# A change to a kernel

A Trainium2 kernel in raw Bass. Each change is traced through the code before it is run; then its result is given, and at the end why.

## The inputs

From the reference program:

~~~python
kernel_name = 'mk_xattn_ffn_d4_seqx_r8_f1ecb8'
~~~

The reference program's inputs, by name, type and shape:

~~~text
x: float32 [16, 64, 512]
ctx_4096: float32 [16, 64, 512]
L0_xattn_Wq: float32 [64, 64]
L0_xattn_bq: float32 [64]
L0_xattn_Wk: float32 [64, 64]
L0_xattn_bk: float32 [64]
L0_xattn_Wv: float32 [64, 64]
L0_xattn_bv: float32 [64]
L0_xattn_Wo: float32 [64, 64]
L0_xattn_bo: float32 [64]
L0_ffn_w_gate: float32 [256, 512]
L0_ffn_s_wgate: float32 [256]
L0_ffn_w_up: float32 [256, 512]
L0_ffn_s_wup: float32 [256]
L0_ffn_w_down: float32 [512, 256]
L0_ffn_s_wdown: float32 [512]
L0_ffn_inv_gate: float32 [512]
L0_ffn_inv_up: float32 [512]
L0_ffn_inv_inter: float32 [256]
L1_xattn_Wq: float32 [512, 4096]
L1_xattn_Wk: float32 [512, 1024]
L1_xattn_Wv: float32 [512, 1024]
L1_xattn_Wo: float32 [4096, 512]
L1_xattn_q_norm_w: float32 [128]
L1_xattn_k_norm_w: float32 [128]
L1_ffn_weight: float32 [512, 512]
L1_ffn_bias: float32 [512]
L2_xattn_Wq: float32 [512, 512]
L2_xattn_Wk: float32 [512, 128]
L2_xattn_Wv: float32 [512, 128]
L2_xattn_Wo: float32 [512, 512]
L2_ffn_A: float32 [64, 16, 512]
L2_ffn_B: float32 [64, 512, 16]
L2_ffn_Wr: float32 [64, 512]
L3_xattn_Wq: float32 [1536, 512]
L3_xattn_Wk: float32 [384, 512]
L3_xattn_Wv: float32 [384, 512]
L3_xattn_Wo: float32 [512, 1536]
L3_ffn_weight_q3: int32 [8192, 32]
L3_ffn_weight_ranges: float16 [8192, 2]
L3_ffn_bias: float16 [512]
~~~

## The kernel

This version passes the check below. Parts that the changes do not touch are left out, as marked.

~~~python
from contextlib import ExitStack
import numpy as np
import concourse.bass as bass
from concourse import mybir
F32 = mybir.dt.float32
F32R = mybir.dt.float32r
BF16 = mybir.dt.bfloat16
F16 = mybir.dt.float16
I32 = mybir.dt.int32
ALU = mybir.AluOpType
ACT = mybir.ActivationFunctionType
AX = mybir.AxisListType.X
ADD, SUB, MUL, MAX, MIN = ALU.add, ALU.subtract, ALU.mult, ALU.max, ALU.min
NT = 8
MAGIC = 12582912.0
K5 = 0.5 * MAGIC
NEG = -3.0e38
EXPO = 0x7F800000
BIG = 31448
def view(ap, offset, dims):
    return bass.AP(tensor=ap.tensor, offset=ap.offset + offset, ap=[list(ap.ap[0])] + [list(d) for d in dims])
def bc(ap, n):
    return ap.unsqueeze(2).broadcast_to([ap.shape[0], ap.shape[1], n])
def bcm(ap, n):
    return ap.unsqueeze(1).broadcast_to([ap.shape[0], n, ap.shape[1]])
def pipeline(starts, stages, first=()):
    at = {s: i for i, s in enumerate(starts)}
    ks = sorted(reversed(range(len(stages))), key=lambda k: stages[k][0] not in first)
    for step in range(starts[-1] + len(stages)):
        out = []
        for k in ks:
            name, on = stages[k]
            u = at.get(step - k)
            if u is not None:
                i = on(u)
                if i is not None:
                    out.append((name, i))
        yield out
def every(u):
    return u
def stage_order():
    order = []
    def run(steps, *pipes):
        n = 0
        while steps is None or n < steps:
            for k, p in enumerate(pipes):
                got = next(p, None)
                if got is None:
                    if k == 0 and steps is None:
                        return
                else:
                    order.extend(got)
            n += 1
    def tile_end(u):
        return u // 4 if u % 4 == 3 else None
    l0 = ["l0_norm", "l0_rows", "l0_project", "l0_scores", "l0_sum", "l0_turn", "l0_weigh", "l0_out"]
    f0 = ["f0_stats", "f0_norm", "f0_quant", "f0_quant_u", "f0_turn", "f0_gate", "f0_silu", "f0_quant2", "f0_turn2",
          "f0_down", "l1_stats", "l1_rows", "l1_turn"]
# ... lines 59 to 68 stand in the diff
    f2 = ["f2_stats", "f2_rows", "f2_turn", "f2_a", "f2_h", "f2_b", "f2_o", "l3_stats", "l3_rows", "l3_turn"]
    def early_odd(u):
        return odd(u) if u < 8 else None
    pipe2 = pipeline(range(16), [("l2_q", early_odd)] + [(s, every) for s in l2[1:6]] + [("l2_c", odd)]
                     + [(s, odd) for s in f2], ("l2_z",))
    pipe_kv = pipeline([0, 2, 4, 6, 7, 8, 9, 10], [("l3_kv", every)])
# ... lines 75 to 77 left out
    f3 = ["f3_stats", "f3_rows", "f3_turn", "f3_mm"]
    pipe3 = pipeline(range(4 * NT), [(s, every) for s in l3] + [(s, end3) for s in f3], ("l3_z",))
# ... lines 80 to 88 stand in the diff
    run(16 + 6 - 8, pipe2)
    order.append(("l3_begin", 0))
    run(None, pipe2, pipe_kv)
    run(None, pipe_kv)
    order.append(("l3_main", 0))
    run(None, pipe3)
    order.append(("end", 0))
# ... lines 96 to 101 stand in the diff
        return [("S", (0, 1))]
    if stage == "l0_turn":
        return [("T", (3,))]
    if stage == "l0_weigh":
        return [(0, (4, 5)), (1, (4, 5))]
    if stage == "l0_out":
        return [("o", (6, 7))]
    if stage == "f0_turn":
        return [("g", (6, 7)), ("u", (6, 7))]
    if stage in ("f0_gate", "f0_turn2", "f0_down", "l1_turn"):
# ... lines 112 to 116 left out
    if stage in ("l1_s", "l1_t", "l1_v"):
# ... lines 118 to 120 left out
    if stage in ("f1_turn", "f1_mm", "l2_turn", "f3_turn", "f3_mm"):
# ... lines 122 to 127 left out
    if stage in ("l2_a", "l2_v", "l2_c", "f2_turn", "f2_a", "f2_o", "l3_turn"):
# ... lines 129 to 133 left out
    if stage in ("f2_h", "f2_b"):
# ... lines 135 to 140 left out
    if stage in ("l3_a", "l3_t", "l3_v"):
# ... lines 142 to 151 left out
        self.bank, self.n = bank, n
def psum_table():
    rings, fillings, table = {}, [0] * 8, {}
    for stage, i in ORDER:
# ... lines 156 to 161 left out
PSUM = psum_table()
def layer_norms():
    stats, rows = {}, {}
    for stage, i in ORDER:
# ... lines 166 to 171 left out
        elif stage in ("f0_norm", "f1_norm") or stage.endswith("_rows") and stage != "l0_rows":
# ... lines 173 to 179 left out
class Gate:
    def __init__(self, e, own):
        self.e, self.own, self.n, self.met = e, own, 0, {}
    def wait_ge(self, sem, value):
        if value > self.met.get(sem.name, 0):
            self.e.wait_ge(sem, value)
            self.met[sem.name] = value
    def mark(self, ins):
        self.n += 1
        ins.then_inc(self.own, 1)
class PoolGate(Gate):
    def __init__(self, e, own):
        super().__init__(e, own)
        self.last, self.sent = None, {}
    def to(self, sem):
        self.sent[sem.name] = self.sent.get(sem.name, 0) + 1
        self.last = sem, self.sent[sem.name]
        return sem, 1
class Signals:
    pass
def build_program(nc, d, out):
    ctx = ExitStack()
    with ctx:
        def sb(name, shape, dt=F32):
            return ctx.enter_context(nc.sbuf_tensor(name, shape, dt))
        def sem(name):
            return ctx.enter_context(nc.semaphore(name))
        S = Signals()
        full = [sem(f"bank{b}_full") for b in range(8)]
        free = [sem(f"bank{b}_free") for b in range(8)]
        for use in PSUM.values():
            use.full, use.free = full[use.bank], free[use.bank]
# ... lines 212 to 218 stand in the diff
                                        sem("f0_q_inter"))
        S.x0f, S.cth, S.ctl = sem("f0_x"), sem("ctx_high"), sem("ctx_low")
        S.xh, S.ss, S.v, S.rr = sem("x_high"), sem("l1_squares"), sem("l1_v"), sem("l1_rms")
        S.wkh, S.wkl, S.w2h, S.w2l = sem("w1_high"), sem("w1_low"), sem("w2kv_high"), sem("w2kv_low")
        S.w3h, S.w3l, S.w3kh, S.w3kl = sem("w3_high"), sem("w3_low"), sem("w3kv_high"), sem("w3kv_low")
        S.f3h, S.f3l = sem("f3_high"), sem("f3_low")
        S.wqh, S.wql, S.woh, S.wol = sem("wq_high"), sem("wq_low"), sem("wo_high"), sem("wo_low")
        S.m, S.r, S.pn, S.oh = sem("att_max"), sem("att_reciprocal"), sem("att_probs"), sem("att_out_high")
        S.mx4, S.xb = sem("mxfp4"), sem("x_bias")
        S.kx, S.e2, S.r2, S.p2 = sem("l2_k_masked"), sem("l2_exp"), sem("l2_reciprocal"), sem("l2_probs")
        S.nm, S.g2, S.w3f = sem("f2_max"), sem("f2_exp"), sem("f3_weight")
        D = Signals()
        D.x = [sem(f"d_row{t}") for t in range(NT)]
        D.cn = [sem(f"d_cn{k}") for k in range(2)]
        D.ident, D.nw, D.w0, D.f0, D.ct = sem("d_ident"), sem("d_nw"), sem("d_w0"), sem("d_f0"), sem("d_ct")
        D.wq1, D.wo1, D.kv1, D.w2q, D.mk = sem("d_wq1"), sem("d_wo1"), sem("d_kv1"), sem("d_w2q"), sem("d_masks")
        D.f1, D.x2, D.wb, D.w2o, D.f2, D.x3 = (sem("d_f1"), sem("d_x2"), sem("d_wb"), sem("d_w2o"), sem("d_f2"),
                                               sem("d_x3"))
        D.wo3, D.w3, D.f3, D.out = sem("d_wo3"), sem("d_w3"), sem("d_f3"), sem("d_out")
        banks = [ctx.enter_context(nc.psum_tensor(f"pb{i}", [128, 1024], F32)) for i in range(4)]
        def bank(use):
            return banks[use.bank // 2][:, 512 * (use.bank % 2):512 * (use.bank % 2) + 512]
        X = sb("X", [128, NT, 512])
# ... lines 242 to 281 left out
        def carve(lo, hi):
            pos = [lo]
            def al(n, dt=F32):
                k = n if dt in (F32, I32) else (n + 1) // 2
                a = big[:, pos[0]:pos[0] + k]
                pos[0] += k
                assert pos[0] <= hi <= BIG, (pos[0], hi)
                return a if dt == F32 else a.bitcast(dt)
            return al
        def slots(al, n, size, dt=F32):
            return [al(size, dt) for _ in range(n)]
# ... lines 293 to 302 left out
        def ctx_rows(part, c, half):
            return view(part, c * 2048 + half * 1024, [[256, 4], [192, 2], [1, 64]])
        def three(xh, xl, yh, yl):
            return (xh, yh), (xh, yl), (xl, yh)
        def q2_rows(b, rp):
            lo = (b % 2 * 2 + rp) * 2048 + b // 2 * 256 + 64
# ... lines 309 to 315 stand in the diff
        wq0, wk0, wv0 = al(128), al(128), al(128)
# ... lines 317 to 324 stand in the diff
        g0, u0, e0, it0 = al(256), al(256), al(256), al(256, BF16)
        mg = al(1)
        qiT, xi0 = g0, e0
        al = carve(R0 + 22788, RW)
# ... lines 329 to 331 left out
        al = carve(RW, BIG)
        wq1, w1 = al(2048), al(1024)
        wo1 = [big[:, R1 + 2048:R1 + 4096]] + [big[:, RF:RF + 2048]] * 7
        al = carve(R0, R1)
# ... lines 336 to 339 left out
        al = carve(RF + 2048, R0 + 27288)
# ... lines 341 to 345 left out
        al = carve(RW, BIG)
        w2q, w2kv = al(2048).rearrange("p (c r n) -> p c r n", c=4, r=4), al(1024)
        al = carve(RF, RF + 520)
        M4, km = al(512), al(8)
        al = carve(R0, R0 + 9784)
# ... lines 351 to 353 left out
        al = carve(R0 + 12384, R0 + 17504)
        w2o = al(2048).rearrange("p (r n) -> p r n", r=4)
        K2, V2 = al(1024), al(2048)
        al = carve(R0 + 9784, R0 + 12384)
# ... lines 358 to 361 left out
        al = carve(RF + 520, RW)
        wa = quarters(al(4096))
        wb = al(4096).rearrange("p (j n) -> p j n", j=8)
        al = carve(R0, R0 + 8192)
# ... lines 366 to 371 left out
        al = carve(R0 + 28256, RW)
        m3, z3, r3 = slots(al, 2, 4), slots(al, 2, 4), slots(al, 2, 4)
        al = carve(RW, BIG)
# ... lines 375 to 403 left out
        def tensor_program(pe):
# ... lines 405 to 422 left out
            def turn_b(p, q):
                on.wait_ge(p.free, p.n)
                pb16 = bank(p).bitcast(BF16)
# ... lines 426 to 438 stand in the diff
                    on.wait_ge(d_cn, n_cn)
                    on.wait_ge(p.free, p.n)
                    pe.matmul(bank(p), wk0, cn[:, 8:520], start=True, stop=True).then_inc(p.full, 1)
                p = PSUM["l0_project", u, "v"]
                C_ = CP[u % 3]
                on.wait_ge(S.cp, 2 * u + 2)
                on.wait_ge(p.free, p.n)
# ... lines 446 to 461 stand in the diff
                p = PSUM["l0_turn", u, "T"]
                on.wait_ge(S.pn0, u + 1)
                on.wait_ge(D.ident, 16)
                on.wait_ge(p.free, p.n)
                for i in range(4):
                    a = pe.transpose(bank(p)[:, i * 128:i * 128 + 128], em[u % 3][:, i * 128:i * 128 + 128], ident[:, :])
                a.then_inc(p.full, 1)
            def l0_weigh(u):
# ... lines 470 to 485 stand in the diff
                    pa = PSUM["l0_weigh", u, k]
                    on.wait_ge(pa.free, pa.n + 1)
# ... lines 488 to 494 stand in the diff
                on.wait_ge(S.qg, t + 1)
                turn_ints(PSUM["f0_turn", t, "g"], xg0, 4)
                on.wait_ge(S.qu, t + 1)
                turn_ints(PSUM["f0_turn", t, "u"], xu0, 4)
            def f0_gate(t):
                p = PSUM["f0_gate", t, "p"]
# ... lines 501 to 509 left out
            def f0_turn2(t):
                on.wait_ge(S.qi, t + 1)
                turn_ints(PSUM["f0_turn2", t, "p"], xi0, 2)
            def f0_down(t):
# ... lines 514 to 519 left out
            def l1_a(i):
# ... lines 521 to 536 left out
                for s in range(2):
                    n = 0
                    for c in range(4):
                        for x, y in three(CXh, CXl, wkh, wkl):
                            a = pe.matmul(bank(p)[:, s * 256:s * 256 + 256], kv_rows(x, c, 2 * t + s),
                                          y[:, 256 * c:256 * c + 256], start=(n == 0), stop=(n == 11),
                                          skip_group_check=True)
# ... lines 544 to 795 left out
            def f3_mm(t):
# ... lines 797 to 801 left out
                for c in range(4):
                    for x, y in three(CXh, CXl, w3fh, w3fl):
                        a = pe.matmul(bank(p), x_rows(x, c, t), y[:, 512 * c:512 * c + 512],
# ... lines 805 to 812 stand in the diff
                      l3_v=l3_v, l3_c=l3_c, f3_mm=f3_mm)
            for stage, i in ORDER:
                if stage in do:
                    do[stage](i)
                elif stage in ("l1_turn", "l2_turn", "f2_turn", "l3_turn", "f3_turn"):
                    turn(stage[:2], i)
        def vector_program(v):
# ... lines 820 to 837 left out
            def rows(kind, t):
# ... lines 839 to 852 left out
                v.tensor_scalar(dst, X[:, t, :], mv[:, n % 4, 0:1], rs[:, n % 4, :], SUB, MUL).then_inc(S.xn, 1)
            def add_x(t, p):
                on.wait_ge(p.full, p.n + 1)
                v.tensor_tensor(X[:, t, :], X[:, t, :], bank(p), ADD).then_inc(p.free, 1)
            def quantise(x, am, sc, rr_, done):
# ... lines 858 to 865 left out
                v.tensor_scalar(x, x, MAGIC - 127.0, MAGIC + 127.0, MAX, MIN).then_inc(done, 1)
            def turn(kind, t):
# ... lines 868 to 875 left out
                v.tensor_tensor(x_tile(CXl, t), quarters(bank(p)), x_tile(CXh, t).bitcast(F32), SUB).then_inc(p.free, 1)
            def low_parts(lo, hi, raw, hd, n, high, low, s, first=0):
                for j in range(first, n):
                    c = slice(512 * j, 512 * j + 512)
                    on.wait_ge(high, n * s + j + 1)
                    v.tensor_tensor(lo[0:hd, c], raw[0:hd, c], hi[0:hd, c].bitcast(F32), SUB).then_inc(low, 1)
            def mxfp4(src, n):
                am, s_ = am4[n % 2], s4[n % 2]
                s3 = src.rearrange("p (g n) -> p g n", g=16)
# ... lines 885 to 909 left out
                v.scalar_tensor_tensor(q4[n % 2].rearrange("p (g n) -> p g n", g=16), bc(top, 32), -1.0, r3_,
                                       MUL, MAX).then_inc(S.mx4, 1)
            def begin(_):
                on.wait_ge(D.ident, 16)
                v.tensor_copy(identb[:, :], ident[:, :]).then_inc(S.zero, 1)
                v.memset(CPt[0], 0.0).then_inc(S.zero, 1)
                v.memset(CPt[1], 0.0).then_inc(S.zero, 1)
# ... lines 917 to 967 stand in the diff
                on.wait_ge(S.dve, on.n)
                on.wait_ge(S.pn0, u - 1)
                v.reciprocal(rc0[u % 2], su0[u % 2]).then_inc(S.rc0, 1)
# ... lines 971 to 976 stand in the diff
                s_ = s0[t % 6]
                on.wait_ge(S.mg, 2 * t + 1)
                quantise(xg0, s_[:, 0:1], s_[:, 1:2], s_[:, 2:3], S.qg)
            def f0_quant_u(t):
# ... lines 981 to 983 left out
            def f0_gate(t):
# ... lines 985 to 991 left out
                v.scalar_tensor_tensor(g0, bank(p)[:, 0:256], s_[:, 1:2], sgw, MUL, MUL).then_inc(S.sg, 1)
                v.scalar_tensor_tensor(u0, bank(p)[:, 256:512], s_[:, 4:5], suw, MUL, MUL).then_inc(p.free, 1)
            def f0_silu(t):
# ... lines 995 to 1006 left out
                v.tensor_scalar(it0, e0, -10.0, 10.0, MAX, MIN).then_inc(S.it, 1)
# ... lines 1008 to 1011 left out
            def f0_down(t):
# ... lines 1013 to 1019 left out
                v.scalar_tensor_tensor(xg0, bank(p), s_[:, 7:8], sdw, MUL, MUL).then_inc(p.free, 1)
# ... lines 1021 to 1036 left out
            def l1_n(i):
# ... lines 1038 to 1111 left out
            def l2_s(b):
                for rp in range(2):
                    n, p = 2 * b + rp, PSUM["l2_s", b, rp]
                    p3 = bank(p).rearrange("p (g k) -> p g k", g=8)
# ... lines 1116 to 1141 left out
            def f2_a(t):
# ... lines 1143 to 1151 left out
                v.tensor_scalar(nm_[:, 0:1], ma[:, 0:1], -1.0, None, MUL).then_inc(S.nm, 1)
# ... lines 1153 to 1169 left out
            def f2_h(t):
# ... lines 1171 to 1174 left out
                for n in range(2):
                    p = PSUM["f2_h", t, n]
                    on.wait_ge(p.full, p.n + 1)
                    v.tensor_tensor(hg[:, n * 512:n * 512 + 512].rearrange("p (g k) -> p g k", g=32),
                                    bank(p).rearrange("p (g k) -> p g k", g=32),
                                    bc(g5[t % 2][:, 32 * n:32 * n + 32], 16), MUL).then_inc(p.free, 1)
# ... lines 1181 to 1206 left out
            def l3_c(i):
# ... lines 1208 to 1211 left out
                if 8 <= i < 16 and i % 2 == 0:
                    j = (i - 8) // 2
                    on.wait_ge(S.f3h, j + 1)
                    c = slice(512 * j, 512 * j + 512)
                    v.tensor_tensor(w3fl[:, c], w3f[:, c], w3fh[:, c].bitcast(F32), SUB).then_inc(S.f3l, 1)
            def f3_mm(t):
                on.wait_ge(S.xb, 8 + t + 1)
# ... lines 1219 to 1226 stand in the diff
                      f2_o=f2_o, l3_begin=l3_begin, l3_kv=l3_kv, l3_main=l3_main, l3_q=l3_q, l3_a=l3_a, l3_z=l3_z, l3_v=l3_v, l3_c=l3_c, f3_mm=f3_mm)
            for stage, i in ORDER:
                if stage in do:
                    do[stage](i)
                elif (stage[:2], i) in SPLIT and stage.endswith("_turn"):
                    turn(stage[:2], i)
                elif stage == "f0_norm":
# ... lines 1234 to 1238 left out
        def scalar_program(a):
            on = Gate(a, S.act)
            def turn(kind, t):
# ... lines 1242 to 1245 left out
                if (kind, t) in SPLIT:
                    a.copy(x_tile(CXh, t), quarters(bank(p))).then_inc(S.xh, 1)
                else:
                    a.copy(x_tile(LT, t), quarters(bank(p))).then_inc(p.free, 1)
            def high_parts(hi, raw, hd, n, loaded, n_loaded, high):
                on.wait_ge(loaded, n_loaded)
                for j in range(n):
                    c = slice(512 * j, 512 * j + 512)
# ... lines 1254 to 1272 stand in the diff
                on.wait_ge(S.zero, 5)
                if t >= 2:
                    s = PSUM["l0_scores", 4 * t - 5, "S"]
                    on.wait_ge(s.full, s.n + 1)
                for s in range(2):
                    y = a.activation(K0[t % 2][64 * s:64 * s + 64, s, 8:520], bank(k)[64 * s:64 * s + 64, :],
# ... lines 1279 to 1285 stand in the diff
                on.wait_ge(p.full, p.n + 1)
                if u >= 2:
                    w = PSUM["l0_weigh", u - 2, 1]
                    on.wait_ge(w.full, w.n + 1)
                a.copy(PT0[u % 2], bank(p)).then_inc(p.free, 1)
            def l0_weigh(u):
                if u >= 2:
                    o = PSUM["l0_out", u - 2, "o"]
                    on.wait_ge(o.full, o.n + 1)
                for h in range(2):
                    p = PSUM["l0_weigh", u, h]
                    on.wait_ge(p.full, p.n + 1)
                    a.copy(AV[u % 2][:, h * 512:h * 512 + 512], bank(p)).then_inc(p.free, 1)
            def l0_out(u):
                if 8 <= u < 16:
                    c, half = divmod(u - 8, 2)
                    on.wait_ge(D.ct, 128)
                    a.copy(ctx_rows(CXh, c, half), ctx_rows(cT, c, half)).then_inc(S.cth, 1)
# ... lines 1304 to 1307 left out
            def f0_turn(t):
# ... lines 1309 to 1313 left out
            def f0_gate(t):
# ... lines 1315 to 1317 left out
            def f0_turn2(t):
# ... lines 1319 to 1509 left out
            def l3_c(i):
# ... lines 1511 to 1515 left out
                if 8 <= i < 16 and i % 2 == 0:
# ... lines 1517 to 1519 left out
                    a.copy(w3fh[:, 512 * j:512 * j + 512], w3f[:, 512 * j:512 * j + 512]).then_inc(S.f3h, 1)
            do = dict(begin=begin, l0_project=l0_project, l0_scores=l0_scores, l0_turn=l0_turn, l0_weigh=l0_weigh,
                      f0_turn=f0_turn, f0_gate=f0_gate, f0_turn2=f0_turn2, l0_out=l0_out, l1_begin=l1_begin, l1_a=l1_a,
# ... lines 1523 to 1530 left out
        def pool_program(g):
            on = PoolGate(g, S.pool)
            def stats(kind, t):
                n = STATS[kind, t]
                on.wait_ge(S.mv, n + 1)
                on.wait_ge(*on.last)
                g.tensor_scalar(ve[:, n % 4, :], mv[:, n % 4, 1:2], 1e-5, None, ADD).then_inc(*on.to(S.pool))
                on.wait_ge(S.zp, 1)
                on.wait_ge(*on.last)
                if n >= 4:
                    on.wait_ge(S.xn, ROWS[STATS_AT[n - 4]] + 1)
                on.wait_ge(*on.last)
                g.tensor_tensor(rs[:, n % 4, :], ve[:, n % 4, :], half[:, 0:1], ALU.pow).then_inc(*on.to(S.rstd))
            def begin(_):
                g.dma_start(qw, d["qw"]).then_inc(D.nw, 16)
                g.dma_start(kw, d["kw"]).then_inc(D.nw, 16)
                g.memset(half[:, :], -0.5).then_inc(*on.to(S.zp))
                for b in CP:
                    on.wait_ge(*on.last)
                    g.memset(b, 0.0).then_inc(*on.to(S.zp))
            def l0_norm(u):
# ... lines 1552 to 1557 left out
                on.wait_ge(S.zp, 4)
                if u >= 3:
                    p = PSUM["l0_project", u - 3, "v"]
                    on.wait_ge(p.full, p.n + 1)
                for s in range(2):
# ... lines 1563 to 1577 stand in the diff
                on.wait_ge(*on.last)
                g.tensor_tensor(e3, e3, bc(rc0[u % 2], 32), MUL).then_inc(*on.to(S.pn0))
            def f0_norm(t):
                on.wait_ge(S.xn, ROWS["f0", t] + 1)
                on.wait_ge(D.f0, 144)
                if t:
                    turned = PSUM["f0_turn", t - 1, "g"]
                    on.wait_ge(turned.full, turned.n + 1)
                on.wait_ge(S.x0f, t - 1)
                on.wait_ge(*on.last)
                g.tensor_tensor(xg0, xb0, ig, MUL).then_inc(*on.to(S.mg))
# ... lines 1589 to 1591 left out
                on.wait_ge(*on.last)
                g.tensor_tensor(xu0, xb0, iu, MUL).then_inc(*on.to(S.mg))
            def f0_silu(t):
# ... lines 1595 to 1598 left out
                on.wait_ge(*on.last)
                g.tensor_tensor(xi0, it0, ii, MUL).then_inc(*on.to(S.mi))
            def f0_down(t):
                p = PSUM["f0_down", t, "p"]
                on.wait_ge(p.free, p.n + 1)
                on.wait_ge(*on.last)
                g.tensor_tensor(X[:, t, :], X[:, t, :], xg0, ADD).then_inc(*on.to(S.x0f))
            def l0_out(u):
                if 8 <= u < 16:
                    c, half = divmod(u - 8, 2)
                    on.wait_ge(S.cth, u - 7)
                    on.wait_ge(*on.last)
                    g.tensor_tensor(ctx_rows(CXl, c, half), ctx_rows(cT, c, half),
                                    ctx_rows(CXh, c, half).bitcast(F32), SUB).then_inc(*on.to(S.ctl))
            def l1_a(i):
                on.wait_ge(S.ss, i + 1)
                on.wait_ge(*on.last)
                g.tensor_scalar(ss[i % 2][:, 0:6], ss[i % 2][:, 0:6], 1.0 / 128, 1e-6, MUL, ADD).then_inc(*on.to(S.pool))
# ... lines 1617 to 1619 left out
                on.wait_ge(*on.last)
                g.tensor_tensor(rr[i % 2][:, 0:6], ss[i % 2][:, 0:6], half[:, 0:6], ALU.pow).then_inc(*on.to(S.rr))
            def probs(j, e_, r):
                on.wait_ge(S.r, j + 1)
                on.wait_ge(*on.last)
                g.tensor_tensor(quarters(e_), quarters(e_), bc(r[j % 2], 128), MUL).then_inc(*on.to(S.pn))
            def l1_z(i):
                probs(i, E1[i % 2], r1)
            def f1_quant(t):
                on.wait_ge(S.mx4, 4 + t + 1)
                on.wait_ge(D.f1, 32)
                on.wait_ge(*on.last)
                g.tensor_tensor(X[:, t, :], X[:, t, :], b4, ADD).then_inc(*on.to(S.xb))
            def l2_a(b):
# ... lines 1634 to 1639 left out
                on.wait_ge(*on.last)
                g.tensor_tensor(KX[b % 2].rearrange("p (g k) -> p g k", g=8), bcm(K2[:, b * 64:b * 64 + 64], 8),
                                bc(km, 64), MUL).then_inc(*on.to(S.kx))
            def l2_z(b):
                for rp in range(2):
                    n = 2 * b + rp
                    s3 = sm[n % 6].rearrange("p (g k) -> p g k", g=8)
                    on.wait_ge(S.r2, n + 1)
                    on.wait_ge(*on.last)
                    g.tensor_tensor(s3, s3, bc(r2[n % 2], 64), MUL).then_inc(*on.to(S.p2))
            def l3_z(i):
                probs(64 + i, E3[i % 2], r3)
            def l3_c(i):
                if i < 8 and i % 2 == 0:
                    c = slice(256 * i, 256 * i + 512)
                    on.wait_ge(D.f3, 288)
                    on.wait_ge(*on.last)
                    g.tensor_copy(w3f[:, c], q3[:, c]).then_inc(*on.to(S.pool))
                    on.wait_ge(*on.last)
                    g.tensor_scalar(w3f[:, c], w3f[:, c], 1.0 / 7.0, None, MUL).then_inc(*on.to(S.pool))
                    on.wait_ge(*on.last)
                    g.tensor_tensor(rg.rearrange("p (t w n) -> p t w n", t=2, w=2), range_rows(mx, i // 2), range_rows(mn, i // 2),
                                    SUB).then_inc(*on.to(S.pool))
                    on.wait_ge(*on.last)
                    g.tensor_tensor(w3f[:, c], w3f[:, c], rg, MUL).then_inc(*on.to(S.pool))
                    on.wait_ge(*on.last)
                    w4_ = w3f[:, c].rearrange("p (t w n) -> p t w n", t=2, w=2)
                    g.tensor_tensor(w4_, w4_, range_rows(mn, i // 2), ADD).then_inc(*on.to(S.w3f))
                if i == 8:
                    on.wait_ge(D.f3, 288)
                    on.wait_ge(*on.last)
                    g.tensor_copy(b3, b3h).then_inc(*on.to(S.w3f))
            def f3_mm(t):
                turned, x = PSUM["f3_turn", t, "p"], PSUM["l3_c", 24 + t, "p"]
                on.wait_ge(x.free, x.n + 1)
                on.wait_ge(S.w3f, 5)
# ... lines 1676 to 1682 stand in the diff
                if stage in do:
                    do[stage](i)
                elif stage.endswith("_stats"):
                    stats(stage[:2], i)
        def sync_program(s):
# ... lines 1688 to 1690 left out
            def load_cn(t):
                cn, d_cn, _ = cn_place(t)
                load(cn[:, 8:520], d["cn"][:, t], d_cn)
            def begin(_):
                load(X[:, 0, :], d["x"][0], D.x[0])
                load(ident[:, :], d["ident"], D.ident)
                on.wait_ge(S.zero, 3)
                load_cn(0)
                load(X[:, 1, :], d["x"][1], D.x[1])
                load_cn(1)
                for t in range(2, NT):
                    load(X[:, t, :], d["x"][t], D.x[t])
                for dst, name in ((wg, "wg"), (wu, "wu"), (wd, "wd"), (ig, "ig"), (iu, "iu"), (ii, "ii"), (sgw, "sgw"),
                                  (suw, "suw"), (sdw, "sdw")):
                    load(dst, d[name], D.f0)
                for c in range(4):
                    for k in range(2):
                        load(view(cT, c * 2048 + 192 * k, [[256, 8], [1, 64]]), d["cT"][:, c, k], D.ct)
                load(wq1, d["w1"][0][:, 0:2048], D.wq1)
                load(w1, d["w1"][0][:, 2048:3072], D.kv1)
            def l0_norm(u):
# ... lines 1712 to 1715 left out
                on.wait_ge(S.cp, 8 * t)
# ... lines 1717 to 1801 left out
            do = dict(begin=begin, l0_norm=l0_norm, l1_begin=l1_begin, l1_a=l1_a, l1_d=l1_d, f1_begin=f1_begin,
# ... lines 1803 to 1814 left out
def host_layout(i):
# ... lines 1816 to 1821 left out
    m["ident"] = np.eye(128, dtype=np.float32)
    def diag(w):
        z = np.zeros((128, 128), np.float32)
        z[:64, :64] = w
        z[64:, 64:] = w
# ... lines 1827 to 1842 stand in the diff
    def rows(w, k):
        return c(w.reshape(k, 128, -1).transpose(1, 0, 2))
    m["wg"] = rows(i["L0_ffn_w_gate"].T, 4)
    m["wu"] = rows(i["L0_ffn_w_up"].T, 4)
    m["wd"] = rows(i["L0_ffn_w_down"].T, 2)
# ... lines 1848 to 1872 left out
    w3 = np.zeros((4, 128, 3584), np.float32)
    for h in range(4):
        w3[h, :, :1536] = rows(i["L3_xattn_Wq"][h * 384:h * 384 + 384].T, 4).reshape(128, 1536)
        w3[h, :96, 1536:] = i["L3_xattn_Wo"][:, h * 384:h * 384 + 384].T.reshape(4, 96, 512).transpose(1, 0, 2).reshape(96, 2048)
    m["w3"] = w3
    m["q3"] = rows(i["L3_ffn_weight_q3"].reshape(512, 512).T, 4).reshape(128, 2048)
    rg = i["L3_ffn_weight_ranges"].reshape(512, 16, 2)
# ... lines 1880 to 1887 stand in the diff
    from concourse.bass_utils import run_bass_kernel_spmd
    arrays = {k: np.ascontiguousarray(v) for k, v in host_layout({k: np.asarray(v) for k, v in inputs.items()}).items()}
# ... lines 1890 to 1896 left out
~~~

## The check

Each version is built for the chip and then run in the instruction-level simulator with its race detector on. The run must end, and the outputs must be finite and agree with the reference within bounds. A version can fail by a data race, a semaphore race, a deadlock, NaN or inf, wrong values, a read of memory that it has not written, or a refusal by the build. The simulator fills memory that was never written with NaN and refuses most reads of bytes that still belong to an earlier tile.

## Change 1, to the kernel above

~~~diff
--- before.py
+++ after.py
@@ -59,10 +59,9 @@
     pipe0 = pipeline(range(4 * NT), [(s, every) for s in l0] + [(s, tile_end) for s in f0], ("l0_sum",))
     def final(u):
         return u - 7 * NT if u >= 7 * NT else None
-    enter = [0, 1, 2, 3, 4, 6, 9, 13] + [14 + i for i in range(7 * NT)]
     l1 = ["l1_a", "l1_n", "l1_b", "l1_s", "l1_z", "l1_t", "l1_v", "l1_d"]
     f1 = ["f1_stats", "f1_norm", "f1_quant", "f1_turn", "f1_mm", "l2_stats", "l2_rows", "l2_turn"]
-    pipe1 = pipeline(enter, [(s, every) for s in l1] + [(s, final) for s in f1], ("l1_n",))
+    pipe1 = pipeline(range(8 * NT), [(s, every) for s in l1] + [(s, final) for s in f1], ("l1_n",))
     def odd(u):
         return u // 2 if u % 2 else None
     l2 = ["l2_q", "l2_a", "l2_s", "l2_z", "l2_t", "l2_v", "l2_c"]
@@ -80,9 +79,11 @@
     order.append(("begin", 0))
     run(4 * NT + 7, pipe0)
     order.append(("l1_begin", 0))
-    run(13, pipe0, pipe1)
+    for _ in range(7):
+        run(2, pipe0)
+        run(1, pipe1)
     order.append(("f1_begin", 0))
-    run(enter[-1] + 8 - 13, pipe1)
+    run(8 * NT - 1 + 8 - 7, pipe1)
     order.append(("l2_begin", 0))
     run(8, pipe1, pipe2)
     order.append(("f2_begin", 0))
@@ -96,6 +97,8 @@
     return order
 ORDER = stage_order()
 def psum_uses(stage, i):
+    if stage == "begin":
+        return [("bo", (6, 7))]
     if stage == "l0_project":
         return ([("q", (6, 7)), ("k", (6, 7))] if i % 4 == 0 else []) + [("v", (2,))]
     if stage == "l0_scores":
@@ -212,7 +215,7 @@
         S.dve, S.act, S.pool = sem("dve_step"), sem("act_step"), sem("pool_step")
         S.mv, S.rstd, S.xn = sem("ln_stats"), sem("ln_rstd"), sem("ln_rows")
         S.zero, S.zp, S.two = sem("dve_constants"), sem("pool_constants"), sem("l0_wo_masked")
-        S.cp, S.qx, S.mx0, S.sub0 = sem("l0_windows"), sem("l0_q_masked"), sem("l0_max"), sem("l0_minus_max")
+        S.cp, S.qx, S.band = sem("l0_windows"), sem("l0_q_masked"), sem("l0_band")
         S.exp0, S.rc0, S.pn0 = sem("l0_exp"), sem("l0_reciprocal"), sem("l0_probs")
         S.mg, S.qg, S.qu = sem("f0_smoothed"), sem("f0_q_gate"), sem("f0_q_up")
         S.sg, S.sx, S.it, S.mi, S.qi = (sem("f0_gate"), sem("f0_exp"), sem("f0_inter"), sem("f0_inter_smoothed"),
@@ -309,7 +312,7 @@
             return CXf[1][:, lo:lo + 128]
         al = carve(R0, RF)
         CPt, CP = slots(al, 2, 528), slots(al, 3, 512)
-        Kbd, VW = slots(al, 2, 2 * 560), slots(al, 4, 1024)
+        Kbd, VW = slots(al, 2, 2 * 560), slots(al, 4, 512)
         qs, Qx, em, PT0, AV = slots(al, 2, 512), slots(al, 2, 1024), slots(al, 3, 512), slots(al, 2, 512), slots(al, 2, 1024)
         mx0, su0, rc0 = slots(al, 2, 16), slots(al, 2, 16), slots(al, 2, 16)
         K0 = [b.rearrange("p (b n) -> p b n", b=2) for b in Kbd]
@@ -317,8 +320,8 @@
         wo0 = al(8 * 128).rearrange("p (h n) -> p h n", h=8)
         wob = CXf[0][:, 64:192]
         bq0, bk0, bo0 = al(1), al(1), al(1)
-        BV = al(16 * 64).rearrange("p (g n) -> p g n", g=16)
-        hm, wmask = al(8), al(32)
+        bv0, hm = al(1), al(8)
+        pad, band, bandb = al(384), al(640), al(640, BF16)
         al = carve(RF, R0 + 22788)
         xb0, xg0, xu0, qgT, quT = al(512, BF16), al(512), al(512), al(512), al(512)
         s0 = slots(al, 6, 12)
@@ -426,13 +429,17 @@
                 for c in range(4):
                     a = pe.transpose(pb16[:, c * 128:c * 128 + 128], q[:, c * 128:c * 128 + 128], identb[:, :])
                 a.then_inc(p.full, 1)
+            def begin(_):
+                p = PSUM["begin", 0, "bo"]
+                on.wait_ge(D.w0, 176)
+                pe.matmul(bank(p)[:, 0:1], wob, bv0, start=True, stop=True).then_inc(p.full, 1)
             def l0_project(u):
                 t, g = divmod(u, 4)
                 cn, d_cn, n_cn = cn_place(t)
                 if g == 0:
                     p = PSUM["l0_project", u, "q"]
                     on.wait_ge(S.xn, ROWS["l0", t] + 1)
-                    on.wait_ge(D.w0, 160)
+                    on.wait_ge(D.w0, 176)
                     on.wait_ge(p.free, p.n)
                     pe.matmul(bank(p), wq0, xn[:, XN["l0", t] % 2, :], start=True, stop=True).then_inc(p.full, 1)
                     p = PSUM["l0_project", u, "k"]
@@ -446,16 +453,21 @@
                 for k in range(4):
                     a = pe.matmul(bank(p)[:, k * 128:k * 128 + 128], C_[:, k * 128:k * 128 + 128], wv0,
                                   start=(k == 0), stop=True, skip_group_check=True)
+                if g in (0, 3):
+                    a = pe.matmul(bank(p)[:, g * 128:g * 128 + 128], pad[:, g // 3 * 128:g // 3 * 128 + 128],
+                                  pad[:, 256:384], start=False, stop=True, skip_group_check=True)
                 a.then_inc(p.full, 1)
             def l0_scores(u):
                 t, g = divmod(u, 4)
                 p, k = PSUM["l0_scores", u, "S"], PSUM["l0_project", 4 * t, "k"]
                 on.wait_ge(S.qx, u + 1)
                 on.wait_ge(k.free, k.n + 1)
-                on.wait_ge(p.free, p.n)
+                on.wait_ge(S.band, 1)
+                on.wait_ge(p.free, p.n)
+                pe.matmul(bank(p), bandb[0:16, 0:128], bandb[0:16, 128:640], start=True, stop=False, skip_group_check=True)
                 for i in range(8):
                     a = pe.matmul(bank(p)[:, i * 64:i * 64 + 64], Qx[u % 2][:, i * 128:i * 128 + 128],
-                                  view(K0[t % 2], (8 * g + i) * 16, [[560, 2], [1, 32]]), start=(i == 0),
+                                  view(K0[t % 2], (8 * g + i) * 16, [[560, 2], [1, 32]]), start=False,
                                   stop=True, skip_group_check=True)
                 a.then_inc(p.full, 1)
             def l0_turn(u):
@@ -470,16 +482,15 @@
                 pT, pv = PSUM["l0_turn", u, "T"], PSUM["l0_project", u, "v"]
                 on.wait_ge(pT.free, pT.n + 1)
                 on.wait_ge(pv.free, pv.n + 1)
-                for h in range(2):
-                    p = PSUM["l0_weigh", u, h]
-                    on.wait_ge(p.free, p.n)
-                    for i in range(4):
-                        n = 4 * h + i
-                        a = pe.matmul(bank(p)[:, i * 128:i * 128 + 128],
-                                      view(VW[u % 4], (n % 2) * 512 + (n // 2) * 128, [[1, 128]]),
-                                      PT0[u % 2][:, (n // 2) * 128:(n // 2) * 128 + 128], start=(i == 0), stop=True,
-                                      skip_group_check=True)
-                    a.then_inc(p.full, 1)
+                p0, p1 = PSUM["l0_weigh", u, 0], PSUM["l0_weigh", u, 1]
+                on.wait_ge(p0.free, p0.n)
+                on.wait_ge(p1.free, p1.n)
+                for j in range(0, 512, 128):
+                    for p, r in (p0, slice(0, 64)), (p1, slice(64, 128)):
+                        a = pe.matmul(bank(p)[:, j:j + 128], VW[u % 4][r, j:j + 128], PT0[u % 2][r, j:j + 128],
+                                      start=(j == 0), stop=True, skip_group_check=True)
+                        if j == 384:
+                            a.then_inc(p.full, 1)
             def l0_out(u):
                 p = PSUM["l0_out", u, "o"]
                 for k in range(2):
@@ -488,7 +499,7 @@
                 on.wait_ge(S.two, 1)
                 on.wait_ge(p.free, p.n)
                 for h in range(8):
-                    a = pe.matmul(bank(p)[:, 0:128], wo0[:, h, :], view(AV[u % 2], h * 16, [[128, 8], [1, 16]]),
+                    a = pe.matmul(bank(p)[:, 0:128], wo0[:, h, :], view(AV[u % 2], h * 16, [[128, 4], [512, 2], [1, 16]]),
                                   start=(h == 0), stop=(h == 7))
                 a.then_inc(p.full, 1)
             def f0_turn(t):
@@ -805,8 +816,8 @@
                                       start=(n == 0), stop=(n == 11))
                         n += 1
                 a.then_inc(p.full, 1)
-            do = dict(l0_project=l0_project, l0_scores=l0_scores, l0_turn=l0_turn, l0_weigh=l0_weigh, l0_out=l0_out,
-                      f0_turn=f0_turn, f0_gate=f0_gate, f0_turn2=f0_turn2, f0_down=f0_down,
+            do = dict(begin=begin, l0_project=l0_project, l0_scores=l0_scores, l0_turn=l0_turn, l0_weigh=l0_weigh,
+                      l0_out=l0_out, f0_turn=f0_turn, f0_gate=f0_gate, f0_turn2=f0_turn2, f0_down=f0_down,
                       l1_a=l1_a, l1_b=l1_b, l1_s=l1_s, l1_t=l1_t, l1_v=l1_v, l1_d=l1_d, f1_turn=f1_turn, f1_mm=f1_mm,
                       l2_begin=l2_begin, l2_q=l2_q, l2_a=l2_a, l2_s=l2_s, l2_t=l2_t, l2_v=l2_v, l2_c=l2_c,
                       f2_a=f2_a, f2_h=f2_h, f2_b=f2_b, f2_o=f2_o, l3_kv=l3_kv, l3_q=l3_q, l3_a=l3_a, l3_t=l3_t,
@@ -917,51 +928,25 @@
                 v.memset(Kbd[0], 0.0).then_inc(S.zero, 1)
                 v.memset(Kbd[1], 0.0).then_inc(S.zero, 1)
                 v.memset(mg, -MAGIC).then_inc(S.zero, 1)
+                p = PSUM["begin", 0, "bo"]
+                on.wait_ge(p.full, p.n + 1)
+                v.tensor_tensor(bo0, bo0, bank(p)[:, 0:1], ADD).then_inc(p.free, 1)
             def l0_norm(u):
                 if u % 4 == 0:
                     stats("l0", u // 4)
             def l0_rows(u):
                 if u % 4 == 0:
                     rows("l0", u // 4)
-            def l0_project(u):
-                t, g = divmod(u, 4)
-                q, p = PSUM["l0_project", 4 * t, "q"], PSUM["l0_project", u, "v"]
-                on.wait_ge(q.free, q.n + 1)
-                on.wait_ge(D.w0, 160)
-                if u >= 2:
-                    s = PSUM["l0_scores", u - 2, "S"]
-                    on.wait_ge(s.full, s.n + 1)
-                v.tensor_tensor(
-                    Qx[u % 2].rearrange("p (n h i) -> p n h i", n=8, h=8),
-                    qs[t % 2][:, g * 128:g * 128 + 128].rearrange("p (n i) -> p n i", i=16).unsqueeze(2)
-                    .broadcast_to([128, 8, 8, 16]),
-                    hm.unsqueeze(1).unsqueeze(3).broadcast_to([128, 8, 8, 16]), MUL).then_inc(S.qx, 1)
-                on.wait_ge(p.full, p.n + 1)
-                on.wait_ge(S.zp, 8)
-                if u >= 4:
-                    a = PSUM["l0_weigh", u - 4, 1]
-                    on.wait_ge(a.full, a.n + 1)
-                for j in range(2):
-                    for s in range(2):
-                        r = 64 * j + 32 * s
-                        y = v.tensor_tensor(
-                            view(VW[u % 4][r:r + 32], j * 512 + s * 64, [[128, 4], [1, 64]]),
-                            bank(p)[r:r + 32, :].rearrange("p (g n) -> p g n", g=4)[:, :, s * 64:s * 64 + 64],
-                            BV[r:r + 32, 4 * g:4 * g + 4, :], ADD)
-                y.then_inc(p.free, 1)
             def l0_scores(u):
                 p = PSUM["l0_scores", u, "S"]
-                s3 = em[u % 3].rearrange("p (g k) -> p g k", k=32)
-                on.wait_ge(p.full, p.n + 1)
-                on.wait_ge(D.w0, 160)
+                s3, p3 = [x.rearrange("p (g k) -> p g k", k=32) for x in (em[u % 3], bank(p))]
+                on.wait_ge(p.full, p.n + 1)
+                on.mark(v.tensor_reduce(mx0[u % 2], p3, AX, MAX))
                 if u >= 3:
                     turned = PSUM["l0_turn", u - 3, "T"]
                     on.wait_ge(turned.full, turned.n + 1)
-                v.tensor_tensor(s3, bank(p).rearrange("p (g k) -> p g k", k=32), bcm(wmask, 16),
-                                ADD).then_inc(p.free, 1)
-                on.wait_ge(p.free, p.n + 1)
-                on.wait_ge(S.sub0, u - 1)
-                v.tensor_reduce(mx0[u % 2], s3, AX, MAX).then_inc(S.mx0, 1)
+                on.wait_ge(S.dve, on.n)
+                v.tensor_tensor(s3, p3, bc(mx0[u % 2], 32), SUB).then_inc(p.free, 1)
             def l0_sum(u):
                 on.wait_ge(S.exp0, u + 1)
                 on.mark(v.tensor_reduce(su0[u % 2], em[u % 3].rearrange("p (g k) -> p g k", k=32), AX, ADD))
@@ -971,6 +956,8 @@
             def l0_out(u):
                 t, g = divmod(u, 4)
                 p, x = PSUM["l0_out", u, "o"], X[:, t, g * 128:g * 128 + 128]
+                bo = PSUM["begin", 0, "bo"]
+                on.wait_ge(bo.free, bo.n + 1)
                 on.wait_ge(p.full, p.n + 1)
                 v.scalar_tensor_tensor(x, bank(p)[:, 0:128], bo0, x, ADD, ADD).then_inc(p.free, 1)
             def f0_quant(t):
@@ -1219,8 +1206,8 @@
                 add_x(t, PSUM["f3_mm", t, "p"])
             marks = Signals()
             marks.gates = {}
-            do = dict(begin=begin, l0_norm=l0_norm, l0_rows=l0_rows, l0_project=l0_project, l0_scores=l0_scores,
-                      l0_sum=l0_sum, l0_out=l0_out, f0_quant=f0_quant, f0_quant_u=f0_quant_u, f0_gate=f0_gate,
+            do = dict(begin=begin, l0_norm=l0_norm, l0_rows=l0_rows, l0_scores=l0_scores, l0_sum=l0_sum,
+                      l0_out=l0_out, f0_quant=f0_quant, f0_quant_u=f0_quant_u, f0_gate=f0_gate,
                       f0_silu=f0_silu, f0_quant2=f0_quant2, f0_down=f0_down, l1_begin=l1_begin, l1_a=l1_a, l1_n=l1_n,
                       l1_b=l1_b, l1_s=l1_s, l1_z=l1_z, l1_v=l1_v, l1_d=l1_d, f1_norm=f1_norm, f1_quant=f1_quant,
                       f1_mm=f1_mm, l2_a=l2_a, l2_s=l2_s, l2_z=l2_z, l2_v=l2_v, l2_c=l2_c, f2_a=f2_a, f2_h=f2_h,
@@ -1254,19 +1241,27 @@
                     a.copy(hi[0:hd, c], raw[0:hd, c]).then_inc(high, 1)
             def begin(_):
                 for dst, name in ((wq0, "wq0"), (wk0, "wk0"), (wv0, "wv0"), (wob, "wo0"), (bq0, "bq0"), (bk0, "bk0"),
-                                  (bo0, "bo0"), (BV, "bv0"), (hm, "hm"), (wmask, "wmask")):
+                                  (bo0, "bo0"), (bv0, "bv0"), (hm, "hm"), (pad, "pad"), (band[0:16], "band")):
                     a.dma_start(dst, d[name]).then_inc(D.w0, 16)
-                on.wait_ge(D.w0, 160)
+                on.wait_ge(D.w0, 176)
                 for h in range(8):
                     y = a.activation(wo0[:, h, :], wob, ACT.Copy, scale=hm[:, h:h + 1])
                 y.then_inc(S.two, 1)
+                a.copy(bandb[0:16], band[0:16]).then_inc(S.band, 1)
             def l0_project(u):
                 t, g = divmod(u, 4)
-                if g:
-                    return
+                if g == 0:
+                    q_and_k(u, t)
+                p = PSUM["l0_project", u, "v"]
+                on.wait_ge(p.full, p.n + 1)
+                if u >= 4:
+                    w = PSUM["l0_weigh", u - 4, 1]
+                    on.wait_ge(w.full, w.n + 1)
+                a.copy(VW[u % 4], bank(p)).then_inc(p.free, 1)
+            def q_and_k(u, t):
                 p, k = PSUM["l0_project", u, "q"], PSUM["l0_project", u, "k"]
                 on.wait_ge(p.full, p.n + 1)
-                on.wait_ge(D.w0, 160)
+                on.wait_ge(D.w0, 176)
                 on.wait_ge(S.qx, 4 * (t - 1))
                 a.activation(qs[t % 2], bank(p), ACT.Identity, bias=bq0, scale=1.0).then_inc(p.free, 1)
                 on.wait_ge(k.full, k.n + 1)
@@ -1279,7 +1274,8 @@
                                      ACT.Identity, bias=bk0[64 * s:64 * s + 64, :], scale=1.0)
                 y.then_inc(k.free, 1)
             def l0_scores(u):
-                on.wait_ge(S.sub0, u + 1)
+                p = PSUM["l0_scores", u, "S"]
+                on.wait_ge(p.free, p.n + 1)
                 a.activation(em[u % 3], em[u % 3], ACT.Exp, scale=8 ** -0.5).then_inc(S.exp0, 1)
             def l0_turn(u):
                 p = PSUM["l0_turn", u, "T"]
@@ -1563,15 +1559,20 @@
                     on.wait_ge(*on.last)
                     g.tensor_copy(view(C_[64 * s:64 * s + 64], s * 32, [[128, 4], [64, 2], [1, 32]]),
                                   view(cn[64 * s:64 * s + 64], k * 128, [[32, 4], [16, 2], [1, 32]])).then_inc(*on.to(S.cp))
-                if u == 0:
-                    for b in VW:
-                        on.wait_ge(*on.last)
-                        g.memset(b, 0.0).then_inc(*on.to(S.zp))
-            def l0_scores(u):
-                s3 = em[u % 3].rearrange("p (g k) -> p g k", k=32)
-                on.wait_ge(S.mx0, u + 1)
+            def l0_project(u):
+                t, k = divmod(u, 4)
+                q = PSUM["l0_project", 4 * t, "q"]
+                on.wait_ge(q.free, q.n + 1)
+                on.wait_ge(D.w0, 176)
+                if u >= 2:
+                    s = PSUM["l0_scores", u - 2, "S"]
+                    on.wait_ge(s.full, s.n + 1)
                 on.wait_ge(*on.last)
-                g.tensor_tensor(s3, s3, bc(mx0[u % 2], 32), SUB).then_inc(*on.to(S.sub0))
+                g.tensor_tensor(
+                    Qx[u % 2].rearrange("p (n h i) -> p n h i", n=8, h=8),
+                    qs[t % 2][:, k * 128:k * 128 + 128].rearrange("p (n i) -> p n i", i=16).unsqueeze(2)
+                    .broadcast_to([128, 8, 8, 16]),
+                    hm.unsqueeze(1).unsqueeze(3).broadcast_to([128, 8, 8, 16]), MUL).then_inc(*on.to(S.qx))
             def l0_sum(u):
                 e3 = em[u % 3].rearrange("p (g k) -> p g k", k=32)
                 on.wait_ge(S.rc0, u + 1)
@@ -1676,7 +1677,7 @@
                 on.wait_ge(turned.free, turned.n + 1)
                 on.wait_ge(*on.last)
                 g.tensor_tensor(X[:, t, :], X[:, t, :], b3, ADD).then_inc(*on.to(S.xb))
-            do = dict(begin=begin, l0_norm=l0_norm, l0_scores=l0_scores, l0_sum=l0_sum, l0_out=l0_out, f0_norm=f0_norm,
+            do = dict(begin=begin, l0_norm=l0_norm, l0_project=l0_project, l0_sum=l0_sum, l0_out=l0_out, f0_norm=f0_norm,
                       f0_silu=f0_silu, f0_down=f0_down, l1_a=l1_a, l1_z=l1_z, f1_quant=f1_quant, l2_a=l2_a, l2_z=l2_z,
                       l3_z=l3_z, l3_c=l3_c, f3_mm=f3_mm)
             for stage, i in ORDER:
@@ -1827,16 +1828,17 @@
         return z
     m["wq0"] = diag(i["L0_xattn_Wq"].T)
     m["wk0"] = diag(i["L0_xattn_Wk"].T)
-    m["wv0"] = c(np.tile(i["L0_xattn_Wv"].T, (2, 2)))
+    m["wv0"] = diag(i["L0_xattn_Wv"].T)
     m["wo0"] = diag(i["L0_xattn_Wo"].T)
     for n in "qko":
         m[f"b{n}0"] = c(np.tile(i[f"L0_xattn_b{n}"], 2)[:, None])
     p = np.arange(128)
-    pos = 32 * np.arange(16)[None, :] + 16 * (p // 64)[:, None] + (p % 32)[:, None] - 8
-    ok = (pos >= 0) & (pos < 512)
-    bv = np.zeros((128, 16, 64), np.float32)
-    bv[ok] = i["L0_xattn_bv"]
-    m["bv0"] = bv
+    m["bv0"] = c(np.tile(i["L0_xattn_bv"], 2)[:, None])
+    m["pad"] = np.zeros((128, 384), np.float32)
+    for b in range(2):
+        m["pad"][b, 32 * b:32 * b + 8] = -1.0
+        m["pad"][b, 128 + 64 + 32 * b + 24:128 + 64 + 32 * b + 32] = -1.0
+        m["pad"][b, 256 + 64 * b:320 + 64 * b] = i["L0_xattn_bv"]
     m["hm"] = ((p[:, None] % 64) // 8 == np.arange(8)[None, :]).astype(np.float32)
     def rep(a, dt=np.float32):
         return np.tile(np.asarray(a)[None, :], (128, 1))
@@ -1880,8 +1882,9 @@
     for k, n in (("mn", 0), ("mx", 1)):
         m[k] = rows(np.repeat(rg[:, :, n].T, 32, axis=0), 4).reshape(128, 4, 2, 2, 128).transpose(0, 1, 3, 2, 4)
     m["b3"] = rep(i["L3_ffn_bias"])
-    q, k = (p % 16)[:, None], np.arange(32)[None, :]
-    m["wmask"] = np.where((k >= q) & (k <= q + 15), 0.0, NEG).astype(np.float32)
+    q, k = np.arange(16)[:, None], np.arange(32)[None, :]
+    inside = np.where((k >= q) & (k <= q + 15), 0.0, NEG)
+    m["band"] = np.concatenate([p[None, :] % 16 == q, np.tile(inside, 16)], 1).astype(np.float32)
     return m
 def kernel(**inputs):
     import concourse.bacc as bacc
~~~

### Trace

1. The hunks in order:
- `enter` is dropped; pipe1 starts at `range(8 * NT)`.
- Seven rounds of two pipe0 steps and one pipe1 step replace `run(13, pipe0, pipe1)`.
- `psum_uses` gains a `begin` use "bo" on (6,7).
- Semaphores `mx0` and `sub0` go; `band` comes.
- `VW` shrinks to 512 columns; `BV` and `wmask` go; `bv0`, `pad`, `band`, `bandb` come.
- TensorE gains a `begin` matmul, a `pad` matmul and a `band` matmul; `l0_weigh` splits by rows; the `l0_out` view changes.
- VectorE loses `l0_project`, takes max and subtract from PSUM, and adds into `bo0`.
- ScalarE gets 11 loads, copies `VW`, and waits on `p.free` before Exp.
- GpSimd loses the `VW` memsets and the subtract, and builds `Qx`.
- Host: `wv0` block diagonal, new `bv0`, `pad`, `band`.

2. Schedule. pipe0 has 32 starts and 21 stages, so 52 steps; 39 run first and 13 remain, which 7×2 covers. `l1_turn` of tile t stands at pipe0 step 4t+23: tiles 4..7 at 39, 43, 47, 51. pipe1 step j follows pipe0 steps 39+2j and 40+2j. Item 4 enters after step 48, item 5 after 50, item 6 after 51, item 7 later still. Every tile is turned before `l1_a` takes it. pipe1 has 79 steps: 7+64+8=79, so nothing drops. Whether some l1 bank is held across stages while f0 fills it stands in omitted lines of `psum_uses`.

3. Does the load count meet the waits? The list is wq0, wk0, wv0, wob, bq0, bk0, bo0, bv0, hm, pad, band: 11×16=176. The printed waits on `D.w0` all read 176. `S.zp` is now 1+3=4; `l0_norm` waits for 4, and the wait for 8 left with the removed vector `l0_project`.

4. The `begin` use takes filling 0 of its bank, so a missing `p.free` wait means a wait for 0. TensorE waits 176, then multiplies `wob` by `bv0`, raising full. VectorE waits full, and by that chain `bo0` has landed; it adds in place and raises free. `l0_out` waits `bo.free, bo.n + 1` before reading `bo0`, which covers the same-engine read after write. Could `begin` lock? ScalarE issues the loads first, waiting on nothing, and VectorE issues its zeroing memsets before waiting for full. It cannot.

5. Space in `carve(R0, RF)`: VW 4096 to 2048 columns; 1024+8+32=1064 becomes 1+8+384+640+320=1353. The total falls by 1759. The later buffers move down, and layer 1 overlays them; the waits in `l1_begin` are omitted. In `ORDER`, `l0_out(31)` at step 38 precedes `l1_begin`, but whether each overlaid write waits for TensorE cannot be read.

6. Band. `band[0:16]` alone is loaded, copied and read, so unwritten partitions are never touched. Shapes: 128+16·32=640; lhsT [16,128], moving [16,512], output one full bank. `S.band` is raised by the copy and awaited. -3e38 stays below the bf16 maximum, so it is finite. The Trainium skill on PSUM says that a first matmul clears the bits over the bank and that a matmul without it adds where the bit is set. The band matmul covers all 512 columns and 128 partitions, so the eight `start=False` matmuls add. Row p takes `inside[p % 16]`, the old `wmask`.

7. Max and subtract. VectorE reduces `p3` to `mx0[u%2]`, marks, waits `S.dve`, then subtracts with one PSUM tensor and one SBUF broadcast: legal. `em[u%3]` is guarded by the transposes of u-3. ScalarE waits `p.free, p.n + 1`, raised by that subtract, before Exp in place. NEG minus a modest maximum is finite and its exponential is 0.

8. `Qx` on GpSimd. It waits for `q.free` (qs written), 176 (hm), and full of `l0_scores` u-2 before rewriting slot u%2. TensorE waits `S.qx` u+1. ScalarE rewrites `qs[t%2]` at 4(t-1): for t=2, 4 products, exactly tile 0. All operands lie in SBUF, as GpSimd needs.

9. `VW`. `CP` is zero but for rows 64s.. at columns 64j+32s.., so the diagonal `wv0` gives row 64j+32s+r values only in columns 64s..64s+63 and zeros elsewhere. ScalarE writes the whole [128,512], so no memset is missed. It waits for full of `l0_weigh(u-4)` bank 1, whose last matmul is the last reader. In a step that stage comes earlier in reversed order: both stand at step u+2, stage 6 before stage 2, so no cycle.

10. Pad. For g=0 it adds into columns 0:128, rows 32b..32b+7; for g=3 into 384:512, rows 64+32b+24..+31. The old mask: G=0, j=0, p%32<8; G=15, j=1, p%32≥24. They agree. The bits there are set by the window matmul, so -bv adds. With probabilities summing to 1, `bo0` plus Wo·bv restores bv elsewhere and cancels it at the padding.

11. `l0_weigh`. Rows 0:64 go to p0, rows 64:128 to p1, each K=64. Do two row tiles write one bank, which the Trainium skill on PSUM forbids? Two consecutive uses of the pair (4,5) are meant for alternate banks; the assignment itself is omitted, but the old code held these two results side by side too. The full increments ride on j=384 of each. AV column is (n%2)·512+(n//2)·128; the view `[[128, 4], [512, 2], [1, 16]]` walks n=0..7 in order: 0, 512, 128, 640. This matches 128 output columns, and `start=(j == 0)` opens each bank once.

12. Host: `band` casts to float32 [16,640]; `bv0` is [128,1]; `pad` is [128,384]. They match their tiles.

13. No printed line yields a fault. The riskiest new access is the row-split pair of writes, closed by separate banks and both `p.free` waits; next is the overlay of moved l0 buffers, resting on omitted waits. The forecast is that the version passes.

Verdict before the run: it passes the check (chance of passing: 79 in 100).

### Result

The version passed the check. It also gave the right result on a Trainium2 chip.

## Why change 1 passed

A near version failed with a data race:

~~~text
PsumBankConflict: PSUM bank conflict (core 0): PE WRITE(pb2) and the earlier PE WRITE(pb2) both use PSUM bank 4, partitions 0-31, and nothing orders them: the earlier instruction is PE instruction #53 and engine PE is only synchronized with PE instructions through #38. PSUM collision: two Tensor Engine matmuls from different row tiles (stationary operands at SBUF partitions 0 and 64, tiling mode 64x128) write the same PSUM bank quadrant (partitions 0-127 and 0-127) without ordering. The PE array runs different row tiles of one tiling mode concurrently; on trn2 this is NRT error 1004 (PSUM_COLLISION) at 4 or more fp32 columns per matmul and silently wrong sums at 1-2 columns.
[cut]
~~~

From that version to this one:

~~~diff
--- before.py
+++ after.py
@@ -483,13 +483,13 @@
                 on.wait_ge(pT.free, pT.n + 1)
                 on.wait_ge(pv.free, pv.n + 1)
-                for h in range(2):
-                    p = PSUM["l0_weigh", u, h]
-                    on.wait_ge(p.free, p.n)
-                    for i in range(4):
-                        j, r = (4 * h + i) // 2 * 128, i % 2 * 64
-                        a = pe.matmul(bank(p)[:, i * 128:i * 128 + 128], VW[u % 4][r:r + 64, j:j + 128],
-                                      PT0[u % 2][r:r + 64, j:j + 128], start=(i == 0), stop=True,
-                                      skip_group_check=True)
-                    a.then_inc(p.full, 1)
+                p0, p1 = PSUM["l0_weigh", u, 0], PSUM["l0_weigh", u, 1]
+                on.wait_ge(p0.free, p0.n)
+                on.wait_ge(p1.free, p1.n)
+                for j in range(0, 512, 128):
+                    for p, r in (p0, slice(0, 64)), (p1, slice(64, 128)):
+                        a = pe.matmul(bank(p)[:, j:j + 128], VW[u % 4][r, j:j + 128], PT0[u % 2][r, j:j + 128],
+                                      start=(j == 0), stop=True, skip_group_check=True)
+                        if j == 384:
+                            a.then_inc(p.full, 1)
             def l0_out(u):
                 p = PSUM["l0_out", u, "o"]
@@ -500,5 +500,5 @@
                 on.wait_ge(p.free, p.n)
                 for h in range(8):
-                    a = pe.matmul(bank(p)[:, 0:128], wo0[:, h, :], view(AV[u % 2], h * 16, [[128, 8], [1, 16]]),
+                    a = pe.matmul(bank(p)[:, 0:128], wo0[:, h, :], view(AV[u % 2], h * 16, [[128, 4], [512, 2], [1, 16]]),
                                   start=(h == 0), stop=(h == 7))
                 a.then_inc(p.full, 1)
~~~

The easiest place to break was the move of `l0_weigh` to half-height operands, `VW[u % 4][r, j:j + 128]`. Stationary operands starting at partitions 0 and 64 are two row tiles, which the PE array runs concurrently. The Trainium skill on PSUM says row tiles may not access one bank at the same time and that the ISA does not prevent it; the message states the same rule.

The line that holds is `for p, r in (p0, slice(0, 64)), (p1, slice(64, 128)):`. Every matmul on rows 0 to 63 writes `p0`, and every one on rows 64 to 127 writes `p1`. That `p1` takes another bank than `p0` rests on the body of `psum_table`, which is omitted; `psum_uses` prints only the pair (4, 5). The simulator refuses two row tiles of one tiling mode that write the same bank quadrant without ordering, and this version passed.

The near version set `r = i % 2 * 64` inside a loop that kept one `bank(p)`, so consecutive matmuls alternated row tiles in one bank. Its message reports exactly that: two PE writes of `pb2` in bank 4, stationary partitions 0 and 64, tiling mode 64x128. Column slices differed, yet the bank quadrant was shared.

Because results are now grouped by `n % 2`, `l0_out` reads `[[128, 4], [512, 2], [1, 16]]`, giving offsets 0, 512, 128, 640, up to 896, in the order n = 0 to 7.

The trace in hindsight. The forecast was right, and step 11 decided it: it asked whether two row tiles share a bank and closed on the separate banks and the `AV` order. Recounted: 11×16=176, 52 and 79 pipeline steps, 1353 columns, a saving of 1759. Step 11 rested on the omitted bank assignment and on the earlier code; step 2 left open whether an l1 bank clashes with f0, and step 5 whether layer 1 overlays moved buffers too early. The simulator pass settles these doubts for this schedule in the simulator, and the chip run returned right results.

To carry over. When a matmul is split so that stationary operands start at different partitions, check that different row tiles of one tiling mode never write one PSUM bank quadrant unordered, even at disjoint columns, and that the reader follows the regrouped result order.
